# A change to a kernel

A Trainium2 kernel in Tile. Each change is traced through the code before it is run; then its result is given, and at the end why.

## The inputs

From the reference program:

~~~python
kernel_name = 'mk_xattn_ffn_d1_seqx_r4_2a1544'
~~~

The reference program's inputs, by name, type and shape:

~~~text
x: float32 [16, 100, 512]
ctx_2048: float32 [16, 361, 512]
L0_xattn_Wq: float32 [512, 512]
L0_xattn_bq: float32 [512]
L0_xattn_Wkv: float32 [512, 1024]
L0_xattn_bkv: float32 [1024]
L0_xattn_Wp: float32 [512, 512]
L0_xattn_bp: float32 [512]
L0_ffn_w13: float32 [2816, 512]
L0_ffn_w2: float32 [512, 1408]
L0_ffn_norm_w: float32 [1408]
~~~

## The kernel

This version passes the check below. Parts that the changes do not touch are left out, as marked.

~~~python
import math
from contextlib import ExitStack
import concourse.bass as bass
import concourse.tile as tile
from concourse import mybir
from concourse.masks import make_identity
from concourse._compat import with_exitstack
F32 = mybir.dt.float32
F32R = mybir.dt.float32r
F16 = mybir.dt.float16
BF16 = mybir.dt.bfloat16
I8 = mybir.dt.int8
U8 = mybir.dt.uint8
AF = mybir.ActivationFunctionType
ALU = mybir.AluOpType
AX = mybir.AxisListType
PSUM = bass.MemoryType.PSUM
DRAM = bass.MemoryType.DRAM
P = 128
C = 512
H = 16
HD = 32
NQ = 1600
NK = 5776
KB = 126
NB = 46
NKP = NB * KB
NT = 13
G = 4
HID = 1408
NF = 11
LN255 = math.log(255.0)
MAGIC = 12582912.0
LAG = 3
WHEN = {
# ... lines 36 to 40 left out
KEYS = ((1, 3, 5, 7, 9, 11), (13, 15, 17, 19, 21, 23), (25, 27, 29, 31, 33, 35), (37, 39, 41, 43, 45, 48))
CHUNKS = ((1536, 1024, 1536, 1024, 656), (1024, 1536, 1024, 1536, 656))
@with_exitstack
def xattn_ffn(ctx: ExitStack, tc: tile.TileContext, xin, ctxt, wq, bq, wkv, bkv, wp, bp, w13, w2, nw, out):
    nc = tc.nc
    qscale = 1.0 / math.sqrt(HD)
    dram = ctx.enter_context(tc.tile_pool(name="dram", bufs=1, space=DRAM))
    const = ctx.enter_context(tc.tile_pool(name="const", bufs=1))
    o_dram = dram.tile([NQ, 3 * P], F32, name="o_dram")
    x1_dram = dram.tile([NQ, C], F32, name="x1_dram")
    q_dram = dram.tile([C, NT * P], BF16, name="q_dram")
    ident_f = const.tile([P, P], F32, name="ident_f")
    make_identity(nc, ident_f)
    ident_b = const.tile([P, P], BF16, name="ident_b")
    nc.vector.tensor_copy(ident_b, ident_f)
    ones_f = const.tile([P, P], F32, name="ones_f")
    nc.vector.memset(ones_f, 1.0)
    ones_m = const.tile([P, P], F32R, name="ones_m")
    ones_l = const.tile([P, P], F32R, name="ones_l")
    with tc.tile_pool(name="mask", bufs=1) as mask:
        mrow = mask.tile([P, P], F32, name="mrow")
# ... lines 62 to 67 left out
    ones_r = const.tile([2, P], F32R, name="ones_r")
    nc.vector.tensor_copy(ones_r, ones_f[0:2, :])
    neg1 = const.tile([P, 1], F16, name="neg1")
    nc.vector.memset(neg1, -1.0)
    magic = const.tile([P, 1], F32, name="magic")
    nc.vector.memset(magic, MAGIC)
    eps_t = const.tile([P, 1], F32, name="eps_t")
    nc.vector.memset(eps_t, 1e-5)
    def bias_parts(f, dst, p0=0):
        m0, m1 = (ident_f[p0 : p0 + 2, p0 + i : p0 + i + 1] for i in (0, 1))
        nc.vector.tensor_copy(dst, f)
        nc.vector.tensor_tensor(f, f, dst.bitcast(F32), ALU.subtract)
        nc.vector.tensor_scalar(f, f, m1, None, ALU.mult)
        nc.vector.scalar_tensor_tensor(dst, dst.bitcast(F32), m0, f, ALU.mult, ALU.add)
    def split(raw, hi, lo, eng):
        nc.scalar.copy(hi, raw)
        eng.tensor_tensor(lo, raw, hi.bitcast(F32), ALU.subtract)
    sv_all = const.tile([P, 4], F32, name="sv_all")
    og = const.tile([P, NT, 2 * HD], F32, name="og")
    ends = ctx.enter_context(tc.tile_pool(name="ends", bufs=1, side="right"))
    kb1 = ends.tile([P, NB * P // 2], F32, name="kb1")
    gen = ctx.enter_context(ExitStack())
    genp = gen.enter_context(tc.tile_pool(name="genp", bufs=1, side="right"))
    kb0 = genp.tile([P, NB * P // 2], F32, name="kb0")
    vraw = genp.tile([P, NB + 4, P], F32, name="vraw")
    kints = [b.bitcast(BF16).rearrange("p (t c) -> p t c", c=P) for b in (kb0, kb1)]
    early = ctx.enter_context(tc.tile_pool(name="early", bufs=1))
    window = early.ring(38656)
    v8 = window.tile([P, NB, P], I8, name="v8")
    stack = [window.tile([P, 8, 3 * HD], BF16, name=f"stack{i}") for i in range(2)]
    qTs, kTs = [], []
    for i in range(2):
        qTs.append(window.tile([3 * HD, NQ], BF16, name=f"qT{i}"))
        kTs.append(window.tile([3 * HD, NKP], BF16, name=f"kT{i}"))
    att = ctx.enter_context(ExitStack())
    main = att.enter_context(tc.tile_pool(name="main", bufs=1))
    bkv_r = main.tile([P, 2 * P], F32R, name="bkv_r")
    qs = main.tile([P, NT, H], F32, name="qs")
    nqs = main.tile([P, NT, H], F32, name="nqs")
    qsp = main.tile([P, H // 2], F32, name="qsp")
    nqsp = main.tile([P, H // 2], F32, name="nqsp")
    usum = main.tile([P, 2, 50], F32, name="usum")
    ring = att.enter_context(tc.tile_pool(name="ring", bufs=2))
    codes = [main.tile([P, NB, P], F16, name=f"codes{i}") for i in range(2)]
# ... lines 112 to 118 left out
    batch = {}
    fin = {}
    exp_ = {}
    live = False
    def load(g, t):
        if g < H // G and t < NB:
            cbs[g, t] = genp.tile([P, 4, P], F32, name=f"cb_{g}_{t}", tag="cb", bufs=3)
            nc.scalar.dma_start(cbs[g, t], ctxt[:, t])
    def prefetch(g, i):
        if i < 4:
            if i == 0:
                wts_g[g] = genp.tile([P, 4, 2 * P], F32, name=f"wkv_{g}", tag="wkv", bufs=1)
            nc.scalar.dma_start(wts_g[g][:, i, :], wkv[:, g, i, :])
        if i:
            load(g, i - 1)
    def first_max(t):
        if t % 2 == 0:
            batch["am", 0, t // 2] = ring.tile([P, 2, G], F32, name=f"am_0_{t}", tag="am", bufs=3)
        nc.vector.tensor_reduce(
            batch["am", 0, t // 2][:, t % 2, :],
            batch["pp", 0, t][:, P:].rearrange("p (h d) -> p h d", d=HD),
            AX.X,
            ALU.max,
            apply_absolute_value=True,
        )
    def first_keep(t):
        pp = batch.pop(("pp", 0, t))
        k = NB + t % 4
        nc.scalar.copy(vraw[:, t : k + 1 : k - t, :], pp.rearrange("p (two c) -> p two c", two=2))
    def unit_pe(g, t, kb):
        if t == 0 and kb == 0:
            kint[g] = kints[g % 2]
            ks[g] = ring.tile([P, NB, G], F32, name=f"ks_{g}", tag="ks")
        if kb == 0 and t % 2 == 0:
            batch["pp", g] = psa.tile([P, 2, 2 * P], F32, name=f"pp_{g}_{t}", tag="pp")
        pp = batch["pp", g][:, t % 2, :]
        nc.tensor.matmul(pp, cbs[g, t][:, kb, :], wts_g[g][:, kb, :], start=(kb == 0), stop=False)
        if kb == 3:
            nc.tensor.matmul(
# ... lines 158 to 160 left out
                start=False,
                stop=True,
            )
    def pair_max(g, u):
        batch["am", g, u] = ring.tile([P, 2, G], F32, name=f"am_{g}_{u}", tag="am", bufs=3)
        nc.vector.tensor_reduce(
            batch["am", g, u],
            batch["pp", g][:, :, P:].rearrange("p t (h d) -> p t h d", d=HD),
            AX.X,
            ALU.max,
            apply_absolute_value=True,
        )
    def pair_keep(g, u):
        pp = batch.pop(("pp", g))
        k = NB // 2 + u % 2
        nc.scalar.copy(
            vraw.rearrange("p (u t) c -> p u t c", t=2)[:, u : k + 1 : k - u],
            pp.rearrange("p t (two c) -> p two t c", two=2),
        )
    def keys_scale(g, u):
        (nc.gpsimd if live else nc.vector).tensor_scalar(
            ks[g][:, 2 * u : 2 * u + 2, :], batch.pop(("am", g, u)), 1.0 / 127.0, 1e-8, ALU.mult, ALU.max
        )
    def keys_inverse(g, u):
        batch["rs", g, u] = ring.tile([P, 2, G], F32, name=f"rs_{g}_{u}", tag="rs", bufs=3)
        nc.vector.reciprocal(batch["rs", g, u], ks[g][:, 2 * u : 2 * u + 2, :])
    def keys_round(g, u):
        k = NB + (2 * u) % 4
        kv = vraw[:, k : k + 2, :].rearrange("p t (h d) -> p (t h) d", d=HD)
        nc.gpsimd.tensor_tensor(
            kv,
            kv,
            batch.pop(("rs", g, u)).rearrange("p t h -> p (t h)").unsqueeze(2).broadcast_to([P, 2 * G, HD]),
            ALU.mult,
        )
        mb = magic.unsqueeze(1).broadcast_to([P, 2, P])
        nc.gpsimd.tensor_tensor(vraw[:, k : k + 2, :], vraw[:, k : k + 2, :], mb, ALU.add)
        nc.gpsimd.tensor_tensor(kint[g][:, 2 * u : 2 * u + 2, :], vraw[:, k : k + 2, :], mb, ALU.subtract)
    def values_max(g, t0):
        t1 = min(t0 + (4 if live else 8), NB)
        if t0 == 0:
            fin["vm"] = genp.tile([P, P], F32, name=f"vm_{g}", tag="vm", bufs=1)
        vm = fin["vm"] if t0 == 0 else genp.tile([P, P], F32, name=f"vp_{g}_{t0}", tag="vp", bufs=1)
        nc.vector.tensor_reduce(
            vm, vraw[:, t0:t1, :].rearrange("p t c -> p c t"), AX.X, ALU.max, apply_absolute_value=True
        )
        if t0:
            nc.vector.tensor_tensor(fin["vm"], fin["vm"], vm, ALU.max)
    def values_turn(g, pool):
        fin["pt"] = pool.tile([P, P], F32, name=f"vmt_{g}", tag="tr")
        nc.tensor.transpose(fin["pt"], fin["vm"], ident_f)
    def values_scale(g):
        vmx = genp.tile([P, 1], F32, name=f"vmx_{g}", tag="vmx", bufs=1)
        nc.vector.reduce_max(vmx, fin["pt"], axis=AX.X)
        nc.vector.tensor_scalar(sv_all[:, g : g + 1], vmx, 1.0 / 127.0, 1e-8, ALU.mult, ALU.max)
        fin["rsv"] = genp.tile([P, 1], F32, name=f"rsv_{g}", tag="rsv", bufs=1)
        nc.vector.reciprocal(fin["rsv"], sv_all[:, g : g + 1])
    def values_diag(g):
        fin["diag"] = genp.tile([P, P], F32, name=f"diag_{g}", tag="vm", bufs=1)
        nc.gpsimd.tensor_scalar(fin["diag"], ident_f, fin["rsv"], None, ALU.mult)
    def values_spread(g, pool):
        fin["pb"] = pool.tile([P, P], F32, name=f"rsvb_{g}", tag="tr")
        nc.tensor.matmul(fin["pb"], ones_f, fin["diag"], start=True, stop=True)
    def values_keep(g):
        fin["rsvb"] = genp.tile([P, P], F32, name=f"rsvs_{g}", tag="vp", bufs=1)
        nc.scalar.copy(fin["rsvb"], fin["pb"])
    def values_divide(g, t0, t1, c0=0, c1=P):
        v = vraw[:, t0:t1, c0:c1]
        by = fin["rsvb"][:, c0:c1].unsqueeze(1).broadcast_to([P, t1 - t0, c1 - c0])
        (nc.gpsimd if live else nc.vector).tensor_tensor(v, v, by, ALU.mult)
    def values_round(g, t0, t1, c0=0, c1=P):
        nc.scalar.copy(v8[:, t0:t1, c0:c1], vraw[:, t0:t1, c0:c1])
    def next_stack():
        exp_["n"] = exp_.get("n", 0) + 1
        return stack[exp_["n"] % 2]
    def keys_split(h, c0, parts=(0, 1, 2)):
        g, hh = divmod(h, G)
        n = min(8, NB - c0)
        if 0 in parts:
            if c0 == 0:
                kT[h] = kTs[h % 2]
            exp_["st", h, c0] = next_stack()
            exp_["kd", h, c0] = ring.tile([P, 8, HD], F32, name=f"kd_{h}_{c0}", tag="kd", bufs=1)
            ki = kint[g][:, c0 : c0 + n, hh * HD : (hh + 1) * HD]
            sc_ = ks[g][:, c0 : c0 + n, hh : hh + 1].broadcast_to([P, n, HD])
        kd = exp_["kd", h, c0][:, :n, :]
        st = [exp_["st", h, c0][:, :n, i * HD : (i + 1) * HD] for i in range(3)]
        if 0 in parts:
            nc.gpsimd.tensor_tensor(kd, ki, sc_, ALU.mult)
            nc.gpsimd.tensor_tensor(st[0], ki, sc_, ALU.mult)
        if 1 in parts:
            nc.gpsimd.tensor_tensor(st[1], kd, st[0], ALU.subtract)
            nc.gpsimd.tensor_tensor(kd, kd, st[0], ALU.subtract)
        if 2 in parts:
            nc.gpsimd.tensor_tensor(st[2], kd, st[1], ALU.subtract)
    def keys_turn(h, c0, pool):
        n = min(8, NB - c0)
        st = exp_.pop(("st", h, c0))
        pt = exp_["pt", h, c0] = pool.tile([3 * HD, 8, P], BF16, name=f"kt_{h}_{c0}", tag="tr")
        for b in range(n):
            nc.tensor.transpose(pt[:, b, :], st[:, b, :], ident_b)
    def keys_keep(h, c0):
        n = min(8, NB - c0)
        nc.scalar.copy(
            kT[h][:, c0 * KB : (c0 + n) * KB].rearrange("p (b k) -> p b k", k=KB), exp_.pop(("pt", h, c0))[:, :n, 2:]
        )
    def query_load(h, c0=0, c1=NQ):
        qT[h] = qTs[h % 2]
        for r in range(3):
            nc.scalar.dma_start(qT[h][r * HD : (r + 1) * HD, c0:c1], q_dram[h * HD : (h + 1) * HD, c0:c1])
    def values_copy(h, i):
        hh = h % G
        if i == 0:
            v16[h] = ring.tile([P, NB, HD], F16, name=f"v16_{h}", tag="v16")
        b0, b1 = (0, NB // 2) if i == 0 else (NB // 2, NB)
        nc.gpsimd.tensor_copy(v16[h][:, b0:b1, :], v8[:, b0:b1, hh * HD : (hh + 1) * HD])
    def values_sum(h, pool):
        ps = exp_["vs", h] = pool.tile([NB, HD], F32, name=f"vs_{h}", tag="tr")
        for d in range(HD):
            nc.tensor.matmul(ps[:, d : d + 1], v16[h][:, :, d], neg1, start=True, stop=True)
    def values_sum_keep(h):
        ps = exp_.pop(("vs", h))
        exp_["s32", h] = ring.tile([NB, HD], F32, name=f"s32_{h}", tag="s32", bufs=1)
        exp_["row0", h] = ring.tile([NB, HD], F16, name=f"row0_{h}", tag="row0", bufs=1)
        nc.scalar.copy(exp_["s32", h], ps)
        nc.scalar.copy(exp_["row0", h], exp_["s32", h])
        nc.scalar.dma_start(v16[h][0:1, :, :], exp_["row0", h])
    def values_rest(h):
        r = exp_["row1", h] = ring.tile([NB, HD], F16, name=f"row1_{h}", tag="row1", bufs=1)
        nc.gpsimd.tensor_tensor(r, exp_.pop(("s32", h)), exp_.pop(("row0", h)), ALU.subtract)
    def values_rest_keep(h):
        nc.scalar.dma_start(v16[h][1:2, :, :], exp_.pop(("row1", h)))
    CH = (480, 480, 448)
    order = [(c, i, kb) for c in range(3) for i in (0, 1) for kb in range(4)]
    def slot(k):
        if k < 11:
            return k % 6 if k < 8 else k - 5
        return 6 + ((k - 11) % 6 if k < 23 else (k - 23) % 5)
    def staging(k, w):
        i = slot(k)
        if i < 6:
            return kb1[:, i * CH[0] : i * CH[0] + w]
        i -= 6
        if i < 3:
            return last["wp"][:, i, :w]
        return (last["x"], last["x3"], last["gq"])[i - 3][:, :w]
    def piece_load(k, eng=nc.scalar):
        if k < 24:
            c, i, kb = order[k]
            c0 = i * HID + sum(CH[:c])
            eng.dma_start(staging(k, CH[c]), w13[:, kb, c0 : c0 + CH[c]])
        else:
            eng.dma_start(staging(k, C), w2[:, k - 24, :])
    def piece_high(k):
        c, i, kb = order[k] if k < 24 else (3, 0, k - 24)
        nc.scalar.copy(last_w[c][0][:, i * 4 + kb, :], staging(k, (*CH, C)[c]))
    def piece_low(k, eng=nc.gpsimd):
        c, i, kb = order[k] if k < 24 else (3, 0, k - 24)
        hi, lo = (m[:, i * 4 + kb, :] for m in last_w[c])
        eng.tensor_tensor(lo, staging(k, (*CH, C)[c]), hi.bitcast(F32), ALU.subtract)
# ... lines 321 to 323 left out
    with (
        tc.tile_pool(name="pro", bufs=2) as pro,
        tc.tile_pool(name="pps", bufs=1, space=PSUM) as pps,
        tc.manual_schedule(),
    ):
        wkh = pro.tile([P, 4, 2 * P], F32R, name="wkh", bufs=1)
        wkl = pro.tile([P, 4, 2 * P], F32R, name="wkl", bufs=1)
        wqh = pro.tile([P, 4, C], F32R, name="wqh", bufs=1)
        wql = pro.tile([P, 4, C], F32R, name="wql", bufs=1)
        bkv_f = pro.tile([P, 2 * P], F32, name="bkv_f", bufs=1)
        bq_r = pro.tile([2, C], F32R, name="bq_r", bufs=1)
        parts = {}
        pairs = {}
        def staged(name, src, rows=P):
            raw = parts[name] = pro.tile([P, C], F32, name=name, tag="raw", bufs=6)
            nc.sync.dma_start(raw[0:rows], src)
        def context(t):
            if t < NB:
                staged(f"cr_{t}", ctxt[:, t].rearrange("p k c -> p (k c)"))
        def context_high(t):
            raw = parts[f"cr_{t}"].rearrange("p (k c) -> p k c", c=P)
            parts["h", t] = pro.tile([P, 4, P], F32R, name=f"ch_{t}", tag="ch", bufs=3)
            nc.scalar.copy(parts["h", t], raw)
        def context_low(t):
            raw = parts.pop(f"cr_{t}").rearrange("p (k c) -> p k c", c=P)
            lo = parts["l", t] = pro.tile([P, 4, P], F32R, name=f"cl_{t}", tag="cl", bufs=3)
            (nc.vector if t % 3 else nc.gpsimd).tensor_tensor(lo, raw, parts["h", t].bitcast(F32), ALU.subtract)
        def first_unit(t):
            hi, lo = parts.pop(("h", t)), parts.pop(("l", t))
            pp = batch["pp", 0, t] = pps.tile([P, 2 * P], F32, name=f"pp_0_{t}", tag="pp", bufs=4)
            for kb in range(4):
                for a, b in ((hi, wkh), (hi, wkl), (lo, wkh)):
                    nc.tensor.matmul(pp, a[:, kb, :], b[:, kb, :], start=(kb == 0 and b is wkh and a is hi), stop=False)
            nc.tensor.matmul(pp, (ones_l if t == NB - 1 else ones_m)[0:2, :], bkv_r[0:2, :], start=False, stop=True)
        def norm_load(t):
            xn = pairs["xn", t] = pro.tile([P, C], F32, name=f"xn_{t}", tag="xn", bufs=3)
            if t < NT - 1:
                nc.scalar.dma_start(xn, xin[t * P : (t + 1) * P, :])
            else:
                nc.scalar.dma_start(xn[0:64, :], xin[t * P : NQ, :])
                nc.scalar.dma_start(xn[64:P, :], xin[t * P : NQ, :])
        def norm_stats(t):
            st = pro.tile([P, 6], F32, name=f"st_{t}", tag="st")
            mv = pairs["mv", t] = pro.tile([P, 2], F32, name=f"mv_{t}", tag="mv")
            nc.vector.bn_stats(st, pairs["xn", t])
            nc.vector.bn_aggr(mv, st)
        def norm_root(t):
            sd = pairs["sd", t] = pro.tile([P, 1], F32, name=f"sd_{t}", tag="sd")
            nc.scalar.activation(sd, pairs["mv", t][:, 1:2], AF.Sqrt, bias=eps_t)
        def norm_apply(t):
            mv, sd = pairs.pop(("mv", t)), pairs.pop(("sd", t))
            nc.vector.reciprocal(sd, sd)
            xn = pairs["xn", t]
            nc.vector.tensor_scalar(xn, xn, mv[:, 0:1], sd, ALU.subtract, ALU.mult)
        def query_transpose(t):
            pt = pps.tile([P, 4, P], F32, name=f"xnt_{t}", tag="xnt")
            xn = pairs.pop(("xn", t))
            for kb in range(4):
                nc.tensor.transpose(pt[:, kb, :], xn[:, kb * P : (kb + 1) * P], ident_f)
            pairs["xT", t] = pt
        def query_move(t):
            pt = pairs.pop(("xT", t))
            xh = pairs["xh", t] = pro.tile([P, 4, P], F32R, name=f"xh_{t}", tag="xh")
            xl = pairs["xl", t] = pro.tile([P, 4, P], F32R, name=f"xl_{t}", tag="xl")
            nc.scalar.copy(xh, pt)
            nc.vector.tensor_tensor(xl, pt, xh.bitcast(F32), ALU.subtract)
        def query_project(t):
            xh, xl = pairs.pop(("xh", t)), pairs.pop(("xl", t))
            pq = pairs["pq", t] = pps.tile([P, C], F32, name=f"pq_{t}", tag="pq", bufs=2)
            for kb in range(4):
                for a, b in ((xh, wqh), (xh, wql), (xl, wqh)):
                    nc.tensor.matmul(pq, a[:, kb, :], b[:, kb, :], start=(kb == 0 and b is wqh and a is xh), stop=False)
            nc.tensor.matmul(pq, ones_r, bq_r, start=False, stop=True)
        def query_codes(t):
            pq = pairs.pop(("pq", t)).rearrange("p (h d) -> p h d", d=HD)
            am = pro.tile([P, H], F32, name=f"qam_{t}", tag="qam")
            nc.vector.tensor_reduce(am, pq, AX.X, ALU.max, apply_absolute_value=True)
            nc.vector.tensor_scalar(qs[:, t, :], am, qscale / 127.0, 1e-8, ALU.mult, ALU.max)
            nc.vector.tensor_scalar(nqs[:, t, :], qs[:, t, :], -1.0, None, ALU.mult)
            rq = pro.tile([P, H], F32, name=f"rq_{t}", tag="rq", bufs=1)
            nc.vector.reciprocal(rq, qs[:, t, :])
            nc.vector.tensor_scalar(rq, rq, qscale, None, ALU.mult)
            qi = pairs["qi", t] = pro.tile([P, C], I8, name=f"qi_{t}", tag="qi", bufs=1)
            nc.vector.tensor_tensor(
                qi.rearrange("p (h d) -> p h d", d=HD), pq, rq.unsqueeze(2).broadcast_to([P, H, HD]), ALU.mult
            )
        def query_store(t):
            q16 = pro.tile([P, C], BF16, name=f"q16_{t}", tag="q16", bufs=1)
            nc.scalar.copy(q16, pairs.pop(("qi", t)))
            q16T = pro.tile([P, 4, P], BF16, name=f"q16T_{t}", tag="q16T")
            nc.sync.dma_start_transpose(q16T, q16)
            nc.sync.dma_start(q_dram[:, t * P : (t + 1) * P].rearrange("(g c) t -> c g t", c=P), q16T)
        jobs = []
        def at(when, fn, *args):
            jobs.append((when, len(jobs), fn, args))
        for i in (0, 1):
            staged(f"wk_{i}", wkv[:, 0, 2 * i : 2 * i + 2, :].rearrange("p k c -> p (k c)"))
        for g in range(4):
            nc.scalar.dma_start(
                bkv_f[32 * g : 32 * g + 2, :], bkv[:, g * 2 * P : (g + 1) * 2 * P].broadcast_to([2, 2 * P])
            )
        kint[0] = kints[0]
        ks[0] = ring.tile([P, NB, G], F32, name="ks_0", tag="ks")
        def halve_weights(name, hi, lo, eng):
            raw = parts.pop(name)
            split(raw.rearrange("p (k c) -> p k c", c=hi.shape[-1]) if len(hi.shape) > 2 else raw, hi, lo, eng)
        for i in (0, 1):
            k = slice(2 * i, 2 * i + 2)
            at(-2.5, halve_weights, f"wk_{i}", wkh[:, k, :], wkl[:, k, :], nc.vector)
        for g in range(4):
            k = slice(32 * g, 32 * g + 2)
            at(-0.5 if g == 0 else 4 + g, bias_parts, bkv_f[k, :], bkv_r[k, :], 32 * g)
        for i in range(4):
            at(i + 0.5, staged, f"wq_{i}", wq[:, i, :])
            at(i + 2.5, halve_weights, f"wq_{i}", wqh[:, i, :], wql[:, i, :], nc.gpsimd)
        at(5.5, staged, "bq", bq.broadcast_to([2, C]), 2)
        at(8.0, lambda: bias_parts(parts.pop("bq")[0:2], bq_r))
        for t in range(NB):
            at(max(t + WHEN["context"], -3.0), context, t)
            at(max(t + WHEN["high"], -2.0), context_high, t)
            at(max(t + WHEN["low"], -2.0), context_low, t)
            at(t, first_unit, t)
            at(t + WHEN["max"], first_max, t)
            at(t + WHEN["keep"], first_keep, t)
            if t % 2:
                u = t // 2
                at(t + WHEN["scale"], keys_scale, 0, u)
                at(t + WHEN["inverse"], keys_inverse, 0, u)
                at(t + WHEN["round"], keys_round, 0, u)
            if t % 8 == 7 or t == NB - 1:
                c0 = t // 8 * 8
                at(t + WHEN["values"], values_max, 0, c0)
                for i in range(3):
                    at(t + WHEN["split"] + (i if t < NB - 1 else 0.5 * i), keys_split, 0, c0, (i,))
                at(t + WHEN["turn" if t < NB - 1 else "last"], keys_turn, 0, c0, pps)
                at(t + WHEN["turn" if t < NB - 1 else "last"], keys_keep, 0, c0)
        for t in range(NT):
            n = WHEN["first"] + WHEN["every"] * t
            for name, fn in (
                ("load", norm_load),
                ("stats", norm_stats),
                ("root", norm_root),
                ("apply", norm_apply),
                ("move", query_move),
                ("project", query_project),
                ("codes", query_codes),
                ("store", query_store),
            ):
                at(max(n + WHEN[name], -2.0), fn, t)
            at(n, query_transpose, t)
        n = WHEN["first"] + WHEN["every"] * 7 + WHEN["store"] + 4
        at(n, query_load, 0, 0, 8 * P)
        for i in range(2):
            at(20 + 10 * i, nc.gpsimd.memset, codes[i], 1024.0)
        n = NB + WHEN["finish"] - 1
        at(n, values_turn, 0, pps)
        at(n, values_scale, 0)
        at(n, values_diag, 0)
        at(n + WHEN["spread"], values_spread, 0, pps)
        at(n + WHEN["spread"], values_keep, 0)
        for i in range(4):
            at(n + WHEN["divide"] + 0.3 * i, values_divide, 0, NB * i // 4, NB * (i + 1) // 4)
            at(n + WHEN["divide"] + 0.3 * i + 0.1, values_round, 0, NB * i // 4, NB * (i + 1) // 4)
        at(n + WHEN["copy"], values_copy, 0, 0)
        at(n + WHEN["copy"] + 0.6, values_copy, 0, 1)
        for i in range(4):
            at(NB - 5 + i, prefetch, 1, i)
# ... lines 491 to 495 left out
        nc.vector.tensor_scalar(nqsp, qsp, -1.0, None, ALU.mult)
    live = True
    late = att.enter_context(tc.tile_pool(name="late", bufs=1, reuse_waits="tile"))
    score = [late.tile([P, NKP], F32, name=f"score{i}") for i in range(2)]
    for s in score:
        nc.gpsimd.memset(s[:, NK:], -1e30)
    small = att.enter_context(tc.tile_pool(name="small", bufs=4))
    psa = ctx.enter_context(tc.tile_pool(name="psa", bufs=1, space=PSUM, reuse_waits="tile"))
    scores_ps = att.enter_context(ExitStack())
    sps = scores_ps.enter_context(tc.tile_pool(name="sps", bufs=1, space=PSUM, reuse_waits="tile"))
    with tc.manual_schedule():
# ... lines 507 to 510 left out
        NTI = len(tiles)
        plan = [{"pool": [], "turn": [], "pe": [], "dve": [], "act0": [], "act": []} for _ in range(NTI + 8)]
        def put(n, where, fn, *args, first=False):
            plan[n][where].insert(0 if first else len(plan[n][where]), lambda: fn(*args))
        def plan_keys(h, n, c0):
            put(n, "pool", keys_split, h, c0)
            put(n + 1, "turn", keys_turn, h, c0, psa)
            put(n + 1, "act0", keys_keep, h, c0)
        def plan_values(h, n0, n1):
            put(n0, "pool", values_copy, h, 0)
            put(n1, "pool", values_copy, h, 1)
            put(n1 + 1, "turn", values_sum, h, psa)
            put(n1 + 1, "act0", values_sum_keep, h)
            put(n1 + 2, "pool", values_rest, h)
            put(n1 + 2, "act", values_rest_keep, h)
        def plan_pair(g, u, n):
            for t in (0, 1):
                for kb in range(4):
                    put(n + t, "pe", unit_pe, g, 2 * u + t, kb)
                put(n + t, "act", load, g, 2 * u + t + 3)
            put(n + 1, "dve", pair_max, g, u)
            put(n + 1, "act", pair_keep, g, u, first=True)
            put(n + 2, "pool", keys_scale, g, u)
            put(n + 2, "dve", keys_inverse, g, u)
            put(n + (4 if 12 < n % 50 < 35 else 3), "pool", keys_round, g, u)
        def open_last():
            gen.close()
            pool = ctx.enter_context(tc.tile_pool(name="last", bufs=1, side="right", reuse_waits="tile"))
            last["bp"] = pool.tile([1, C], F32, name="bp_s")
            nc.scalar.dma_start(last["bp"], bp)
            last["wp"] = pool.tile([P, 4, C], F32, name="wp_s")
            last["x"] = pool.tile([P, C], F32, name="x_s")
            last["o"] = pool.tile([P, 3 * P], F32, name="o_s")
            last["oT"] = pool.tile([P, 3, P], F32, name="oT_s")
            last["og"] = pool.tile([P, NT, 2 * HD], F32, name="og7")
            last_w[0] = [pool.tile([P, 8, CH[0]], F32R, name=f"w13{p}_0") for p in "hl"]
        def weight_load(kb):
            nc.scalar.dma_start(last["wp"][:, kb, :], wp[:, kb, :])
        def weight_scale(kb):
            w = last["wp"][:, kb, :]
            nc.gpsimd.tensor_scalar(w, w, sv_all[:, kb : kb + 1], None, ALU.mult)
        def part_load(j, o):
            r = height[j]
            nc.scalar.dma_start(last["o" if o else "x"][:r], (o_dram if o else xin)[j * P : j * P + r, :])
        def part_turn(j):
            r = height[j]
            pt = last["pt"] = psa.tile([P, 4, P], F32, name=f"pot_{j}", tag="pp")
            for kb in range(3):
                nc.tensor.transpose(pt[:, kb, :r], last["o"][:r, kb * P : (kb + 1) * P], ident_f[:r, :r])
        def part_keep(j):
            r = height[j]
            nc.scalar.copy(last["oT"][:, :, :r], last.pop("pt")[:, 0:3, :r])
        def part_project(j, i, kb):
            r = height[j]
            if i == 0 and kb == 0:
                last["po"] = psa.tile([P, C], F32, name=f"ppo_{j}", tag="pp")
            c = slice(i * 2 * P, (i + 1) * 2 * P)
            a, b = (last["oT"][:, kb, :r], last["wp"][:, kb, c]) if kb < 3 else (ones_f[0:1, :r], last["bp"][:, c])
            nc.tensor.matmul(last["po"][:r, c], a, b, start=(kb == 0), stop=(kb == 3))
        def part_add(j):
            r = height[j]
            nc.vector.tensor_tensor(last["x"][:r], last.pop("po")[:r], last["x"][:r], ALU.add)
        def part_store(j):
            r = height[j]
            nc.scalar.dma_start(x1_dram[j * P : j * P + r, :], last["x"][:r])
        def keep_busy(first, tag="pp"):
            if first:
                batch["busy"] = psa.tile([P, 2 * P], F32, name="busy", tag=tag)
            nc.tensor.matmul(batch["busy"], ident_f, last["wp"][:, 3, 0 : 2 * P], start=True, stop=True)
        def keep_warm(h):
            busy = psa.tile([P, C], F32, name="warm", tag="pp")
            for _ in range(2):
                nc.tensor.matmul(busy, ident_b[0 : 3 * HD, :], kT[h][:, 0:C], start=True, stop=True)
        T = {}
        tail_ps = []
        def open_tail():
            T["nw"] = window.tile([P, HID], F32, name="nw_b")
            T["x1s"] = [window.tile([P, C], F32, name=f"x1_{i}") for i in range(4)]
            T["hTs"] = [window.tile([P, 4, P], F32R, name=f"hT_{i}") for i in range(3)]
            T["xn"] = window.tile([P, C], F32, name="xn2")
            T["rl"] = [window.tile([P, CH[0]], F32, name=f"rl_{i}") for i in range(2)]
            T["inv1"] = window.tile([P, NT], F32, name="inv1")
            T["tiny"] = window.tile([P, 2, 24], F32, name="tiny")
            T["rw"] = [window.tile([P, CH[0]], F32, name=f"rw_{i}") for i in range(2)]
            T["gq"] = window.tile([P, HID], BF16, name="gq")
            T["gT"] = window.tile([P, NF, P], F32R, name="gT")
# ... lines 597 to 599 left out
        def norm_weights():
            nc.scalar.dma_start(T["nw"], nw.broadcast_to([P, HID]))
        def tiny(t, r, i, n=1):
            return T["tiny"][:r, t % 2, i : i + n]
        def turn_ps(name, dtype, shape):
            T["turn"] = T.get("turn", 0) + 1
            if tail_ps and T["turn"] % 2:
                return tail_ps[0].tile(shape, dtype, name=name, tag="t4")
            return psa.tile(shape, dtype, name=name, tag="tr")
        def a_load(t):
            r = height[t]
            T["x1", t] = T["x1s"][t % 4]
            (nc.scalar if t < 2 else nc.sync).dma_start(T["x1", t][:r], x1_dram[t * P : t * P + r, :])
        def a_turn(t):
            r = height[t]
            pt = turn_ps(f"ott_{t}", F32, [P, P])
            for i, o in enumerate((og, last["og"])):
                if t < NT - 1:
                    nc.tensor.matmul(pt[64 * i : 64 * i + 64, :], o[:, t, :], ident_f, start=True, stop=True)
                else:
                    for j in (0, 1):
                        q = slice(j * 64, j * 64 + 64)
                        p0 = 64 * i + HD * j
                        nc.tensor.matmul(pt[p0 : p0 + HD, :r], o[q, t, 0:HD], ident_f[q, q], start=True, stop=True)
            nc.scalar.copy(last["oT"][:, t % 3, :r], pt[:, :r])
        def a_project(t):
            r = height[t]
            po = T["po", t] = psa.tile([P, C], F32, name=f"po_{t}", tag="pp")
            nc.tensor.matmul(po[:r], last["oT"][:, t % 3, :r], last["wp"][:, 3, :], start=True, stop=True)
        def a_norm(t):
            r = height[t]
            x1 = T["x1", t]
            nc.vector.tensor_tensor(x1[:r], T.pop(("po", t))[:r], x1[:r], ALU.add)
            mv = tiny(t, r, 6, 2)
            nc.vector.bn_stats(tiny(t, r, 0, 6), x1[:r])
            nc.vector.bn_aggr(mv, tiny(t, r, 0, 6))
        def a_codes(t):
            r = height[t]
            x1, xn, inv1 = T["x1", t], T["xn"], T["inv1"]
            mean, var, sd, top, am = (tiny(t, r, i) for i in (6, 7, 8, 9, 20))
            nc.vector.tensor_scalar(xn[:r], x1[:r], mean, None, ALU.subtract)
            nc.vector.tensor_reduce(top, xn[:r], AX.X, ALU.max, apply_absolute_value=True)
            nc.vector.tensor_scalar(am, top, 1e-5 * math.sqrt(1e-5), 1.0 / 127.0, ALU.max, ALU.mult)
            nc.vector.reciprocal(am, am)
            nc.vector.tensor_scalar(xn[:r], xn[:r], am, MAGIC, ALU.mult, ALU.add)
            nc.vector.tensor_scalar(T["hq"][:r], xn[:r], MAGIC, None, ALU.subtract)
            nc.scalar.activation(sd, var, AF.Sqrt, bias=eps_t[:r])
        def a_scale(t):
            r = height[t]
            sd, top = tiny(t, r, 8), tiny(t, r, 9)
            i1 = T["inv1"][:r, t : t + 1]
            nc.vector.reciprocal(sd, sd)
            nc.vector.tensor_scalar(i1, top, sd, 1e-5, ALU.mult, ALU.max)
            nc.vector.tensor_scalar(i1, i1, 1.0 / 127.0, None, ALU.mult)
        def a_keep(t):
            r = height[t]
            ph = turn_ps(f"ph_{t}", BF16, [P, 4, P])
            for kb in range(4):
                nc.tensor.transpose(ph[:, kb, :r], T["hq"][:r, kb * P : (kb + 1) * P], ident_b[:r, :r])
            hT = T["h", t] = T["hTs"][t % 3]
            if t > 1:
                nc.scalar.copy(hT[:, :, :r], ph[:, :, :r])
            else:
                nc.vector.tensor_copy(hT, ph)
        def b_up(t, c):
# ... lines 665 to 667 left out
            p1 = tail_ps[0].tile([P, 512], F32, name=f"p1_{t}_{c}", tag="p1", bufs=2)
            p3 = tail_ps[0].tile([P, 512], F32, name=f"p3_{t}_{c}", tag="p3", bufs=2)
# ... lines 670 to 685 left out
        def b_gate(t, c):
            r = height[t]
            w = CH[c]
            c0 = sum(CH[:c])
            g = T["g"][t % 2][:r, c0 : c0 + w]
            p3, rl, rw = T.pop(("c", t, c))
            i1 = T["inv1"][:r, t : t + 1]
            nc.vector.scalar_tensor_tensor(rl[:r, :w], p3[:r, :w], i1, rl[:r, :w], ALU.mult, ALU.mult)
            nc.scalar.activation(rl[:r, :w], rl[:r, :w], AF.Square, accum_out=tiny(t, r, 10 + c))
            nc.vector.scalar_tensor_tensor(g, p3[:r, :w], i1, rw[:r, :w], ALU.mult, ALU.mult)
            nc.vector.tensor_reduce(tiny(t, r, 13 + c), g, AX.X, ALU.max, apply_absolute_value=True)
# ... lines 697 to 711 left out
        def b_turn(t):
            r = height[t]
            gq, gT = T["gq"], T["gT"]
            for f0 in range(0, NF, 4):
                n = min(4, NF - f0)
                pg = turn_ps(f"pg_{t}_{f0}", BF16, [P, 4, P])
                for i in range(n):
                    nc.tensor.transpose(pg[:, i, :r], gq[:r, (f0 + i) * P : (f0 + i + 1) * P], ident_b[:r, :r])
                nc.scalar.copy(gT[:, f0 : f0 + n, :r], pg[:, :n, :r])
        def b_down(t):
            r = height[t]
            gT = T["gT"]
            py = T["py", t] = psa.tile([P, C], F32, name=f"py_{t}", tag="oacc")
            for f in range(NF):
                for p in (0, 1):
                    nc.tensor.matmul(
                        py[:r], gT[:, f, :r], last_w[3][p][:, f, :], start=(f == 0 and p == 0), stop=(f == NF - 1 and p == 1)
                    )
        def b_out(t):
            r = height[t]
            py, x1 = T.pop(("py", t)), T.pop(("x1", t))
            nc.vector.scalar_tensor_tensor(x1[:r], py[:r], tiny(t, r, 19), x1[:r], ALU.mult, ALU.add)
            nc.sync.dma_start(out[t * P : t * P + r, :], x1[:r])
        for g in range(H // G):
            base = g * 50
            h = g * G
            for hx, starts in zip(range(h + 1, min(h + 5, H)), KEYS):
                for i in range(6):
                    plan_keys(hx, base + starts[i], 8 * i)
            if g == 0:
                put(2, "act", query_load, h, 8 * P, NQ)
                put(1, "turn", values_sum, h, psa)
                put(1, "act0", values_sum_keep, h)
                put(2, "pool", values_rest, h, first=True)
                put(2, "act0", values_rest_keep, h)
            for hx, n0, n1, n2 in ((h + 1, 5, 4, 8), (h + 2, 18, 18, 20), (h + 3, 30, 30, 32), (h + 4, 43, 50, 50)):
                if hx < H:
                    put(base + n0, "act", query_load, hx)
                    plan_values(hx, base + n1, base + n2)
            if g + 1 == H // G:
                for kb in range(4):
                    put(base + 4, "act", weight_load, kb)
                    put(base + 6, "pool", weight_scale, kb)
                for j in range(NT):
                    n = base + 6 + 3 * j
                    put(n - 1, "act", part_load, j, True)
                    put(n + 1, "turn", part_turn, j)
                    put(n + 1, "act0", part_keep, j)
                    put(n + 1, "act", part_load, j, False)
                    for kb in range(4):
                        put(n + 2, "pe", part_project, j, 0, kb)
                        put(n + 3, "pe", part_project, j, 1, kb)
                    if len(plan[n + 1]["turn"]) == 1:
                        for kb in range(4):
                            put(n + 1, "pe", keep_busy, kb == 0, "tr")
                    put(n + 3, "dve", part_add, j)
                    put(n + 4, "act0", part_store, j)
                for k in range(8):
                    n = base + (38 + k // 2 if k < 6 else 42)
                    put(n, "act", piece_load, k)
                    put(n + 2, "act", piece_high, k)
                    put(n + 3, "pool", piece_low, k)
                for k in range(8, 15):
                    put(base + 41 + k // 2, "act", piece_load, k)
                put(base + 46, "act", open_tail)
                for n in range(base + 45, base + 50):
                    for kb in range(3 if n == base + 49 else 4):
                        put(n, "pe", keep_busy, kb == 0)
                put(base + 47, "act", norm_weights)
                put(base + 46, "act", a_load, 0)
                put(base + 46, "act", a_load, 1)
                put(base + 48, "act", piece_load, 15)
                put(base + 48, "turn", a_turn, 0)
                put(base + 49, "pe", a_project, 0)
                put(base + 49, "turn", a_turn, 1)
                break
            for u in range(NB // 2):
                plan_pair(g + 1, u, base + 2 * u)
            x = base + NB - 1
            for n in range(x + 1, base + 50):
                for _ in range(4):
                    put(n, "pe", keep_warm, h + 3)
            for i in range(12):
                put(base + (42 if i == 9 else min(NB, 4 * i + 4)), "dve", values_max, g + 1, 4 * i)
            put(x + 2, "turn", values_turn, g + 1, psa)
            put(x + 2, "dve", values_scale, g + 1)
            put(x + 3, "pool", values_diag, g + 1, first=True)
            put(x + 3, "turn", values_spread, g + 1, psa)
            put(x + 3, "act0", values_keep, g + 1)
            put(x + 4, "pool", values_divide, g + 1, 0, NB, 0, HD)
            put(x + 4, "act", values_round, g + 1, 0, NB, 0, HD)
            for i in range(12):
                n = x + (6 + (i - 1) // (2 if g + 2 < H // G else 4) if i else 4)
                put(n, "pool", values_divide, g + 1, 4 * i, min(4 * i + 4, NB), HD, P)
                put(n, "act", values_round, g + 1, 4 * i, min(4 * i + 4, NB), HD, P)
            if g + 2 < H // G:
                for i in range(4):
                    put(x + 1 + i, "act", prefetch, g + 2, i)
        rTs = {}
        oacc = {}
        WINDOWS = (
            ((0, 0, 0), (1, 1, 8), (0, 1, 8), (0, 1, 16), (0, 1, 14)),
            ((0, 0, 0), (1, 0, 8), (0, 2, 8), (0, 1, 16), (0, 1, 14)),
        )
        def av(n, a, b):
            h, t = tiles[n]
            if t < NT - 1:
                if t == 0 and a == 0:
                    oacc[h] = psa.tile([P, NT, HD], F32, name=f"oacc_{h}", tag="oacc")
                for bl in range(a, b):
                    nc.tensor.matmul(
                        oacc[h][:, t, :],
                        rTs[n, bl // 23][:, bl % 23, :],
                        v16[h][:, bl, :],
# ... lines 826 to 828 left out
            else:
                for i in (0, 1):
                    for bl in range(a, b):
                        nc.tensor.matmul(
                            oacc[h][i * 64 : (i + 1) * 64, t, :],
                            rTs[n, bl // 23][:, bl % 23, i * 64 : (i + 1) * 64],
                            v16[h + i][:, bl, :],
                            start=(bl == 0),
                            stop=(bl == NB - 1),
                        )
            if b == NB and (t == NT - 1 or (t == NT - 2 and h % 2 == 1)):
                evacuate(h, n, 0 if h < H - 1 else 10)
            elif b == NB and h == H - 1 and t in (5, 9):
                evacuate(h, n, 0 if t == 5 else 6)
        def evacuate(h, n, t0):
            i = h % 2
            to = og if h < H - 2 else last["og"]
            n1 = n % 50 + 1
            t1 = tiles[n][1] + 1
            k = t1 - t0
            ru = small.tile([P, 13], F32, name=f"ru_{h}_{t0}", tag="ru")
            nc.vector.tensor_tensor(ru[:, :k], usum[:, 0, n1 - k : n1], usum[:, 1, n1 - k : n1], ALU.add)
            nc.vector.reciprocal(ru[:, :k], ru[:, :k])
            m = min(k, 12)
            nc.vector.tensor_tensor(
                to[:, t0 : t0 + m, i * HD : (i + 1) * HD],
                oacc[h][:, t0 : t0 + m, :],
                ru[:, 0:m].unsqueeze(2).broadcast_to([P, m, HD]),
                ALU.mult,
            )
            if i == 0:
                nc.vector.tensor_scalar(to[:, 12, 0:HD], oacc[h][:, 12, :], ru[:, 12:13], None, ALU.mult)
            elif h < H - 4:
                leave.append((h - 1, og))
        def store(h, og):
            c0 = h * HD
            nc.sync.dma_start(
                o_dram[0 : 12 * P, c0 : c0 + 2 * HD].rearrange("(t p) c -> p t c", p=P), og[:, 0:12, :]
            )
            for j in (0, 1):
                nc.sync.dma_start(
                    o_dram[12 * P : NQ, c0 + j * HD : c0 + (j + 1) * HD], og[j * 64 : (j + 1) * 64, 12, 0:HD]
                )
        def exponentials(which, i):
            n, sc, cd, nb, s1 = which
            b0 = i * NB // 2
            b1 = b0 + NB // 2
            nc.scalar.activation(
                cd[:, b0:b1, :].bitcast(U8).rearrange("p b (k two) -> p b k two", two=2)[:, :, 2:, 0],
                sc[:, b0 * KB : b1 * KB].rearrange("p (b k) -> p b k", k=KB),
                AF.Exp,
                bias=nb,
                scale=s1,
                accum_out=usum[:, i, n % 50 : n % 50 + 1],
            )
            r = late.tile([P, NB // 2, P], F16, name=f"rT_{n}_{i}", tag="rT", bufs=4)
            rTs[n, i] = r
            nc.sync.dma_start_transpose(r, cd[:, b0:b1, :].rearrange("p b k -> p (b k)"))
        pend = None
        leave = []
        ready = []
        for n in range(NTI):
            todo = plan[n]
            if n == NTI - 46:
                open_last()
            for fn in todo["pool"]:
                fn()
            h, t = tiles[n]
            sc = score[n % 2]
            cd = codes[n % 2]
            mx = small.tile([P, 5], F32, name=f"mx_{n}", tag="mx")
            col = 0
            quarters = list(todo["pe"])
            for c in range(5):
                w = CHUNKS[n % 2][c]
                which = (n + c) % 2
                sl = sps.tile([P, 1024 if which else 1536], F32, name=f"sl_{n}_{c}", tag=f"sl{which}")
                for x0 in range(0, w, 512):
                    x1 = min(w, x0 + 512)
                    if t < NT - 1:
                        nc.tensor.matmul(
                            sl[:, x0:x1],
                            qT[h][:, t * P : (t + 1) * P],
                            kT[h][:, col + x0 : col + x1],
                            start=True,
                            stop=True,
                        )
                    else:
                        for i in (0, 1):
                            nc.tensor.matmul(
                                sl[i * 64 : (i + 1) * 64, x0:x1],
                                qT[h + i][:, t * P : NQ],
                                kT[h + i][:, col + x0 : col + x1],
                                start=True,
                                stop=True,
                            )
                nc.vector.tensor_scalar(
                    sc[:, col : col + w], sl[:, :w], 1.0, None, ALU.mult, ALU.max, accum_out=mx[:, c : c + 1]
                )
                col += w
                turn, units, blocks = WINDOWS[n % 2][c]
                if turn:
                    for fn in todo["turn"]:
                        fn()
                    for fn in todo["act0"]:
                        fn()
                    if pend is not None:
                        exponentials(pend, 1)
                        pend = None
                    while leave:
                        store(*leave.pop())
                for _ in range(units):
                    if quarters:
                        quarters.pop(0)()
                if c == 0 and n >= LAG:
                    ready.append((n - LAG, 0))
                while blocks and ready:
                    m, b0 = ready.pop(0)
                    b1 = min(NB, b0 + blocks)
                    av(m, b0, b1)
                    blocks -= b1 - b0
                    if b1 < NB:
                        ready.insert(0, (m, b1))
                if c == 3:
                    m1 = small.tile([P, 1], F32, name=f"m1_{n}", tag="m1")
                    nc.gpsimd.tensor_scalar(m1, mx[:, 0:1], mx[:, 1:2], mx[:, 2:3], ALU.max, ALU.max)
            for fn in todo["dve"]:
                fn()
            for fn in todo["act"]:
# ... lines 958 to 960 left out
            m2 = small.tile([P, 1], F32, name=f"m2_{n}", tag="m2")
            nb = small.tile([P, 1], F32, name=f"nb_{n}", tag="nb")
            nc.gpsimd.tensor_scalar(m2, mx[:, 3:4], mx[:, 4:5], m1, ALU.max, ALU.max)
            nc.gpsimd.tensor_scalar(nb, m2, s2, LN255, ALU.mult, ALU.add)
            pend = (n, sc, cd, nb, s1)
            exponentials(pend, 0)
        def parts(k0, k1):
            for k in range(k0, k1):
                piece_high(k)
                piece_low(k, nc.vector if k % 2 else nc.gpsimd)
                for after in range(k + 1, 35):
                    if k >= 11 and slot(after) == slot(k):
                        piece_load(after, nc.sync)
                        break
        scores_ps.close()
        tail_ps.append(ctx.enter_context(tc.tile_pool(name="tps", bufs=1, space=PSUM, reuse_waits="tile")))
# ... lines 977 to 996 left out
        wts = ctx.enter_context(tc.tile_pool(name="wts", bufs=1, reuse_waits="tile"))
        last_w[3] = [wts.tile([P, NF, C], F32R, name=f"w2{p}") for p in "hl"]
        for c in (1, 2):
            last_w[c] = [wts.tile([P, 8, CH[c]], F32R, name=f"w13{p}_{c}") for p in "hl"]
# ... lines 1001 to 1078 left out
_INS = [
# ... lines 1080 to 1108 left out
def kernel(**inputs):
# ... lines 1110 to 1113 left out
    for i, a in enumerate(_layout(inputs)):
        arrays[f"in_{i}"] = a
        args.append(nc.dram_tensor(f"in_{i}", a.shape, mybir.dt.from_np(a.dtype), kind="ExternalInput").ap())
    args.append(nc.dram_tensor("out_0", (NQ, C), F32, kind="ExternalOutput").ap())
# ... lines 1118 to 1122 left out
~~~

## The check

Each version is built for the chip and then run in the instruction-level simulator with its race detector on. The run must end, and the outputs must be finite and agree with the reference within bounds. A version can fail by a data race, a semaphore race, a deadlock, NaN or inf, wrong values, a read of memory that it has not written, or a refusal by the build. The simulator fills memory that was never written with NaN and refuses most reads of bytes that still belong to an earlier tile. Tile gives a tile its slot at its first write; tiles of one tag take their slots in the order in which the code first writes them, while other ready work may be reordered; a deadlock over slots is found when the kernel is built.

## Change 1, to the kernel above

~~~diff
--- before.py
+++ after.py
@@ -196,13 +196,12 @@
         mb = magic.unsqueeze(1).broadcast_to([P, 2, P])
         nc.gpsimd.tensor_tensor(vraw[:, k : k + 2, :], vraw[:, k : k + 2, :], mb, ALU.add)
         nc.gpsimd.tensor_tensor(kint[g][:, 2 * u : 2 * u + 2, :], vraw[:, k : k + 2, :], mb, ALU.subtract)
-    def values_max(g, t0):
-        t1 = min(t0 + (4 if live else 8), NB)
-        if t0 == 0:
+    def values_max(g, t0, t1, c0=0, c1=P):
+        if t0 == 0 and c0 == 0:
             fin["vm"] = genp.tile([P, P], F32, name=f"vm_{g}", tag="vm", bufs=1)
-        vm = fin["vm"] if t0 == 0 else genp.tile([P, P], F32, name=f"vp_{g}_{t0}", tag="vp", bufs=1)
+        vm = fin["vm"][:, c0:c1] if t0 == 0 else genp.tile([P, P], F32, name=f"vp_{g}_{t0}", tag="vp", bufs=1)
         nc.vector.tensor_reduce(
-            vm, vraw[:, t0:t1, :].rearrange("p t c -> p c t"), AX.X, ALU.max, apply_absolute_value=True
+            vm, vraw[:, t0:t1, c0:c1].rearrange("p t c -> p c t"), AX.X, ALU.max, apply_absolute_value=True
         )
         if t0:
             nc.vector.tensor_tensor(fin["vm"], fin["vm"], vm, ALU.max)
@@ -452,7 +451,7 @@
                 at(t + WHEN["round"], keys_round, 0, u)
             if t % 8 == 7 or t == NB - 1:
                 c0 = t // 8 * 8
-                at(t + WHEN["values"], values_max, 0, c0)
+                at(t + WHEN["values"], values_max, 0, c0, t + 1)
                 for i in range(3):
                     at(t + WHEN["split"] + (i if t < NB - 1 else 0.5 * i), keys_split, 0, c0, (i,))
                 at(t + WHEN["turn" if t < NB - 1 else "last"], keys_turn, 0, c0, pps)
@@ -791,8 +790,10 @@
             for n in range(x + 1, base + 50):
                 for _ in range(4):
                     put(n, "pe", keep_warm, h + 3)
-            for i in range(12):
-                put(base + (42 if i == 9 else min(NB, 4 * i + 4)), "dve", values_max, g + 1, 4 * i)
+            for i in range(8):
+                put(base + 30 + 2 * i, "dve", values_max, g + 1, 0, 30, 16 * i, 16 * i + 16)
+            put(base + 43, "dve", values_max, g + 1, 30, 38)
+            put(base + 46, "dve", values_max, g + 1, 38, NB)
             put(x + 2, "turn", values_turn, g + 1, psa)
             put(x + 2, "dve", values_scale, g + 1)
             put(x + 3, "pool", values_diag, g + 1, first=True)
@@ -846,20 +847,29 @@
             n1 = n % 50 + 1
             t1 = tiles[n][1] + 1
             k = t1 - t0
+            c = slice(i * HD, (i + 1) * HD)
             ru = small.tile([P, 13], F32, name=f"ru_{h}_{t0}", tag="ru")
-            nc.vector.tensor_tensor(ru[:, :k], usum[:, 0, n1 - k : n1], usum[:, 1, n1 - k : n1], ALU.add)
+            late = h >= H - 4
+            (nc.vector if late else nc.gpsimd).tensor_tensor(
+                ru[:, :k], usum[:, 0, n1 - k : n1], usum[:, 1, n1 - k : n1], ALU.add
+            )
             nc.vector.reciprocal(ru[:, :k], ru[:, :k])
+            if not late:
+                nc.scalar.copy(to[:, t0:t1, c], oacc[h][:, t0:t1, :])
+                by = ru[:, :k].unsqueeze(2).broadcast_to([P, k, HD])
+                put(n + 1, "pool", nc.gpsimd.tensor_tensor, to[:, t0:t1, c], to[:, t0:t1, c], by, ALU.mult)
+                if i:
+                    put(n + 3, "turn", store, h - 1, to)
+                return
             m = min(k, 12)
             nc.vector.tensor_tensor(
-                to[:, t0 : t0 + m, i * HD : (i + 1) * HD],
+                to[:, t0 : t0 + m, c],
                 oacc[h][:, t0 : t0 + m, :],
                 ru[:, 0:m].unsqueeze(2).broadcast_to([P, m, HD]),
                 ALU.mult,
             )
             if i == 0:
                 nc.vector.tensor_scalar(to[:, 12, 0:HD], oacc[h][:, 12, :], ru[:, 12:13], None, ALU.mult)
-            elif h < H - 4:
-                leave.append((h - 1, og))
         def store(h, og):
             c0 = h * HD
             nc.sync.dma_start(
@@ -885,7 +895,6 @@
             rTs[n, i] = r
             nc.sync.dma_start_transpose(r, cd[:, b0:b1, :].rearrange("p b k -> p (b k)"))
         pend = None
-        leave = []
         ready = []
         for n in range(NTI):
             todo = plan[n]
@@ -935,8 +944,6 @@
                     if pend is not None:
                         exponentials(pend, 1)
                         pend = None
-                    while leave:
-                        store(*leave.pop())
                 for _ in range(units):
                     if quarters:
                         quarters.pop(0)()
~~~

### Trace

1. The hunks, in order.
 - `values_max` now takes `t1` and a column range. It touches `fin["vm"]` (tag "vm", bufs=1, shared with `diag`), tag "vp", and `vraw`.
 - The prologue call passes `t + 1`.
 - The live plan replaces twelve calls by eight column slices of blocks 0..30, then two full-width calls (30..38 and 38..46).
 - `evacuate` gets a local `late`. For `h < H - 4` it adds on gpsimd, copies `oacc` by ScalarE, and puts the multiply and the store into `plan`.
 - `leave` and its drain loop are removed.

2. Prologue calls. At t=7, c0=0, so t1=8; at t=15 it is 8..16; at t=45, c0=40 and t1=46. Formerly t1 was `min(t0 + 8, NB)`, which gives 8, 16 and 46. The column defaults are 0..128, so `fin["vm"]` is written whole at t0=0. These calls keep their meaning.

3. Is `vraw` ready for the live calls? `plan_pair(g + 1, u, base + 2 * u)` puts `pair_keep` at n+1, that is, at base+2u+1 in "act". Blocks 28 and 29 are u=14, kept at base+29, and the first slice is at base+30. Blocks up to 37 are u=18, kept at base+37, before base+43. Blocks up to 45 are u=22, kept at base+45, before base+46. Every block is kept before its reduction is issued, and Tile derives the wait from the tracked accesses.

4. Slice shapes. The output `fin["vm"][:, c0:c1]` is [128,16], and the input view `vraw[:, 0:30, c0:c1]` rearranged is [128,16,30] reduced over X. They agree. The creation test `t0 == 0 and c0 == 0` holds only for i=0, so one tile serves all eight slices.

5. Do all eight slices precede the first full-width merge? The positions `base + 30 + 2 * i` are 30, 32, 34, 36, 38, 40, 42 and, for i=7, 44. The merge `put(base + 43, "dve", values_max, g + 1, 30, 38)` stands at 43. Its last line is `nc.vector.tensor_tensor(fin["vm"], fin["vm"], vm, ALU.max)`, which reads all 128 columns.

6. Running group g=0 (base=0): at n=30, `vm_1` takes the "vm" slot and columns 0..15 are written. At n=36, columns 48..63 are written. At n=42, columns 96..111 are written. At n=43 the merge reads columns 0..127, but columns 112..127 (bytes 448..511 of the row) have no write under `vm_1`. The slot's previous holder is `diag_0`, tag "vm", bufs=1, written by `values_diag(0)`, and before it `vm_0`. Those 64 bytes per partition therefore still hold another tile's data.

7. Could the order be swapped by scheduling? The loop runs `for fn in todo["dve"]: fn()` for n=43 before n=44, inside `tc.manual_schedule()`, so the merge is traced before the slice. Even were the slice's data present by chance, dependencies follow trace order: the n=44 write is later than the n=43 read. No line writes columns 112..127 of `vm_1` earlier. A second consequence is that the n=44 slice overwrites those columns and drops blocks 30..37 from the maximum.

8. `evacuate`: the local name `late`. It is assigned inside `evacuate` only; `exponentials` has its own scope and still resolves `late.tile` to the pool. The name is harmless.

9. Operand legality there. `usum` and `ru` are SBUF, so the gpsimd add is allowed. `oacc` is PSUM and is read by `nc.scalar.copy`, which the Trainium skill's PSUM page permits to ScalarE and denies to GpSimd; the gpsimd multiply touches only `to` and `ru`, both SBUF. Shapes: for even h, evacuation at t=12 gives k=13; for odd h, at t=11, k=12. The copy `to[:, t0:t1, c]` is [128,13,32] or [128,12,32], matching the printed destinations before the change. The operands hold up.

10. Are the deferred operations ever run? `evacuate` receives n from `av(m, b0, b1)`, so n is the lagged tile m; `t1 = tiles[n][1] + 1` relies on that. `ready.append((n - LAG, 0))` with LAG=3 means the current iteration is at least m+3. The quotas per iteration are 0, 8, 8, 16, 14, a sum of 46 = NB, so `b == NB` arrives at c=4 of iteration m+3.

11. With real numbers: the even head 0 ends at m=12 (t=12) if a pair's 13 and 12 tiles are consecutive; the `tiles` list is left out, but the argument needs only m. Evacuation happens in iteration 15. `put(n + 1, "pool", ...)` adds to plan[13], whose "pool" list ran at the start of iteration 13. `put(n + 3, "turn", store, ...)` adds to plan[15], whose "turn" list ran at c=1 of iteration 15 (WINDOWS has turn at c=1 for both parities), before c=4. Neither function is ever called, since the printed main loop passes each plan entry once.

12. Consequence: the division by the row sums is lost, and `store` is not called for heads 0..11. The removed `leave` drain was the printed path to `store`, the only printed writer of `o_dram`. In the last group, `part_load(j, True)` reads `o_dram` at base+5 onward, without any printed write before it. That is a second unwritten read, in group 3, far later than n=43 of group 0. How the builder treats a DRAM tile that is read but never written is not settled by the printed lines.

13. Weighing: two faults are certain on every schedule. The first met in execution is the n=43 merge reading 16 columns of `vm_1` that still belong to the earlier `diag_0`. The later one, `o_dram` read without a write, is of the same kind. Wrong maxima and missing normalisation come behind both. The forecast is a refused read of unwritten or earlier-tile bytes at that merge.

Verdict before the run: it reads memory that it has not written, or goes out of bounds (chance of passing: 2 in 100).

### Result

The version read memory that it had not written, or went out of bounds.

~~~text
RuntimeError: Attempt to read data for sbuf tensor vm_1_5326 (id: 672) accessed memory that's potentially conflicting with
  - diag_0_2038 (line 218, id: 382)
~~~

## Trying a fix

Steps 5 to 7 found it: `vm_1_5326` is read whole at n=43 while `diag_0_2038` still owns its last columns. The repair puts the first merge behind the eighth slice. Steps 10 to 12 found a second slip, also mended: `plan` entries must count from iteration n + LAG.

~~~diff
--- before.py
+++ after.py
@@ -793,5 +793,5 @@
             for i in range(8):
                 put(base + 30 + 2 * i, "dve", values_max, g + 1, 0, 30, 16 * i, 16 * i + 16)
-            put(base + 43, "dve", values_max, g + 1, 30, 38)
+            put(base + 44, "dve", values_max, g + 1, 30, 38)
             put(base + 46, "dve", values_max, g + 1, 38, NB)
             put(x + 2, "turn", values_turn, g + 1, psa)
@@ -858,7 +858,7 @@
                 nc.scalar.copy(to[:, t0:t1, c], oacc[h][:, t0:t1, :])
                 by = ru[:, :k].unsqueeze(2).broadcast_to([P, k, HD])
-                put(n + 1, "pool", nc.gpsimd.tensor_tensor, to[:, t0:t1, c], to[:, t0:t1, c], by, ALU.mult)
+                put(n + LAG + 1, "pool", nc.gpsimd.tensor_tensor, to[:, t0:t1, c], to[:, t0:t1, c], by, ALU.mult)
                 if i:
-                    put(n + 3, "turn", store, h - 1, to)
+                    put(n + LAG + 3, "turn", store, h - 1, to)
                 return
             m = min(k, 12)
~~~

At base + 44 the slice is appended before the merge, so `vm_1` is fully written. Evacuation in iteration m+3 now schedules the multiply for m+4 and the store for m+6. For head 11, m likely is 149: the store falls in "turn" of 155, ahead of the first `part_load` in "act" of 155. `og` is next overwritten well after that. The remaining risk is a left-out use of `leave` or a wait cycle between engines. Chance of passing: 87 in 100.

The patched version passed the check.

The run confirms that the build and check accept the merge at 44 and the `LAG` entries; it was not run on a chip, and no run tested either hunk alone. The patch cures the fault: at 44 the last slice stands ahead of the merge in the same "dve" list. It issues the merge one step later than the change did. Closer slice steps would also do. The forecast's 149 for head 11 rested on the left-out `tiles` list.

## Why change 1 failed

The rule comes from the check's text: the simulator refuses most reads of bytes that still belong to an earlier tile. Before the change, the call with `t0` 0 wrote the whole tile in one reduction at base + 4, ahead of every merge.

The second fault has its own rule: the main loop passes each plan list once, so an entry made later is never called. The drain of `leave` at the next "turn" used to protect the store, and the division ran at once.

A chip would be harmed too (not run): the merge takes in `diag_0`'s values, then the slice at 44 overwrites those columns and loses blocks 30 to 37. The last merge restores only blocks 38 to 45, so the value scales can come out too small.

The trace in hindsight. The trace's forecast was right, and step 6 decided it. One detail of step 11 is false: for the even head 0 no `store` entry is put at all, since that `put` stands under `if i:`. It is made only for odd heads, where it comes too late by the same argument, so the step's conclusion stands. Step 11 leans on the unprinted `tiles` list only for its example of m=12. The patched version does not keep the second fault of steps 10 and 11: its entries land at m+4 and m+6, after the evacuation in iteration m+3. The failing run stopped earlier and so shows nothing of what that fault does in the simulator. What an unwritten `o_dram` would have given in the simulator stays not run; the build, whose treatment of it step 12 left open, accepted it.

To carry over. When one reduction into a tile is split into slices scheduled at separate steps, list every slice's step and check that the last precedes the first read of the whole tile; within one step, the order in the list decides. When work is deferred into a per-step plan, compare the target step with the step that makes the entry, lag included.
